# A change to a kernel

A Trainium2 kernel in raw Bass for eight cores. Each change is traced through the code before it is run; then its result is given, and at the end why.

## The inputs

From the reference program:

~~~python
kernel_name = 'mk_recurrent_d1_jaxref_r8_1d55e1'
_drawn_inputs = setup_inputs
def setup_inputs(seed: int=0):
    np.random.seed(seed)
    _w = jnp.asarray
    def _L0_attn_setup():
        import jax, jax.numpy as jnp
        import numpy as np
        B, L, D, H = (2, 256, 128, 16)
        Dh = D // H
        key = jax.random.key(seed)
        kx, kq, kk, kv, ko = jax.random.split(key, 5)
        scale = 1.0 / np.sqrt(D)
        return {'x': jax.random.normal(kx, (B, L, D), dtype=jnp.float32), 'Wq': jax.random.normal(kq, (D, H, Dh), dtype=jnp.float32) * scale, 'Wk': jax.random.normal(kk, (D, H, Dh), dtype=jnp.float32) * scale, 'Wv': jax.random.normal(kv, (D, H, Dh), dtype=jnp.float32) * scale, 'Wout': jax.random.normal(ko, (H, Dh, D), dtype=jnp.float32) * (1.0 / np.sqrt(D))}
    _L0_attn_in = _L0_attn_setup()
    def _L0_ffn_setup():
        import jax, jax.numpy as jnp
        import numpy as np
        DIM = 128
        HIDDEN = 384
        SCALE = 1.0 / 127.0
        def _dequant(w_int, dtype):
            return w_int.astype(dtype) * jnp.asarray(SCALE, dtype)
        key = jax.random.key(seed)
        k_x, k_g, k_u, k_d = jax.random.split(key, 4)
        x = jax.random.normal(k_x, (4, 256, DIM), dtype=jnp.float32)
        w_gate = jax.random.randint(k_g, (HIDDEN, DIM), -127, 128, dtype=jnp.int32)
        w_up = jax.random.randint(k_u, (HIDDEN, DIM), -127, 128, dtype=jnp.int32)
        w_down = jax.random.randint(k_d, (DIM, HIDDEN), -127, 128, dtype=jnp.int32)
        return {'x': x, 'w_gate': w_gate, 'w_up': w_up, 'w_down': w_down}
    _L0_ffn_in = _L0_ffn_setup()
    _d = {'L0_attn_x': _L0_attn_in['x'], 'L0_attn_Wq': _L0_attn_in['Wq'], 'L0_attn_Wk': _L0_attn_in['Wk'], 'L0_attn_Wv': _L0_attn_in['Wv'], 'L0_attn_Wout': _L0_attn_in['Wout'], 'L0_ffn_w_gate': _L0_ffn_in['w_gate'], 'L0_ffn_w_up': _L0_ffn_in['w_up'], 'L0_ffn_w_down': _L0_ffn_in['w_down']}
    _x0 = _d['L0_attn_x']
    _d['L0_attn_x'] = jax.random.normal(jax.random.fold_in(jax.random.key(seed), 1), (16, 512, 128), dtype=_x0.dtype)
    del _x0
    return _d
def setup_inputs(seed=0):
    import zlib
    import numpy as np
    out = dict(_drawn_inputs(seed))
    spreads = {}
    factors = {}
    for name, (base, spread) in spreads.items():
        noise = np.random.default_rng([zlib.crc32(name.encode()), seed]).standard_normal(out[name].shape)
        drawn = base * np.exp(spread * noise) if base else spread * noise
        out[name] = jnp.asarray(drawn.astype(out[name].dtype))
    for name, factor in factors.items():
        out[name] = (out[name] * factor).astype(out[name].dtype)
    return out
~~~

## The kernel

This version passes the check below. Parts that the changes do not touch are left out, as marked.

~~~python
from contextlib import ExitStack
import concourse.bass as bass
from concourse import mybir
F32 = mybir.dt.float32
BF16 = mybir.dt.bfloat16
I32 = mybir.dt.int32
ACT = mybir.ActivationFunctionType
ALU = mybir.AluOpType
AXIS_X = mybir.AxisListType.X
CORES = 8
BATCHES, L, D, H = 16, 512, 128, 16
NB = BATCHES // CORES
E = D // H
HID = 384
T = L // 128
HC = HID // 128
SL = H // 2
QUARTERS = 4
N_Q = NB * QUARTERS
PAIRS = [(0, 0), (0, 1), (1, 0), (1, 1), (0, 2), (2, 0)]
MAX_ROW, MAX_STEP = 6, 32
G = 64
GROUPS = L // G
MASKED = -3.0e38
TWO_ONES = 1.0019378662109375
SCALE = 1.0 / 127.0
EPS = 1e-5
NEWTON = 3
WARM_UP = 8
TILES = [([7], slice(7, 8)), ([6, 0], slice(6, 8)), ([5, 1], slice(5, 8, 2)), ([4, 2], slice(4, 8, 3)), ([3], slice(3, 4))]
N_T = len(TILES)
PASS2 = [[(0, 0, 0)], [(1, 0, 0)], [(0, 1, 0), (0, 3, 384)], [(1, 1, 0), (1, 3, 384)], [(0, 2, 0), (1, 2, 256)]]
UNITS = 2 * len(PASS2)
MASKS = 7
MASKS_FOR = (2, 6, 7, 6)
STEPS = 10
BEHIND = 8
ATTEND_AT = {7: (0, 0, L), 11: (1, 128, L), 13: (3, 384, L), 14: (2, 256, L)}
ATTEND_LAST = {9: (0, 0, L), 11: (1, 128, L), 13: (3, 384, L), 14: (2, 256, L)}
def start1(n):
    return STEPS * n
def start2(n):
    return start1(n + 1) + BEHIND
LAST = start2(N_Q - 1) + 24
NORMS = [(half, 0, T) for half in range(2 * NB - 1)] + [(2 * NB - 1, 0, T // 2), (2 * NB - 1, T // 2, T)]
OUTS = [(b, 0, T) for b in range(NB - 1)] + [(NB - 1, 0, T // 2), (NB - 1, T // 2, T)]
O_EV_AT = {start2(2 * half + 1) + (14 if t1 == T else 11): p for p, (half, t0, t1) in enumerate(NORMS)}
BEFORE = [(("xT", 0), "m"), (("qk", 0, 0), "a0"), (("qk", 0, 1), "a1"), (("gate", 0, 0), "s0"), (("up", 0, 0), "s1"),
          (("gate", 0, 1), "o"), (("xT", 1), "m"), (("qk", 1, 0), "b0"), (("qk", 1, 1), "b1"), (("up", 0, 1), "m")]
FILL = [(("gate", 0, 2), "s0"), (("up", 0, 2), "s1"), (("v", 0), "o"), (("v", 1), "m"),
        (("gate", 1, 0), "s0"), (("up", 1, 0), "s1"), (("gate", 1, 1), "o"), (("up", 1, 1), "m"),
        (("gate", 1, 2), "s0"), (("up", 1, 2), "s1"), (("down", 0), "o")]
def make_jobs():
    at = {}
    for step, job in enumerate(FILL):
        at.setdefault(step, []).append(job)
    for n in range(N_Q):
        at.setdefault(start1(n + 1) + 1, []).append((("max", n), "m"))
    at.setdefault(start1(2) + 5, []).append((("down", 1), "m"))
    for p, (half, t0, t1) in enumerate(NORMS):
        k = start2(2 * half + 1)
        if t1 - t0 == T:
            at.setdefault(k + 16, []).append((("o_nat", p), "m"))
        else:
            at.setdefault(k + 16 if t0 else k + 12, []).append((("o_nat", p), "a0" if t0 else "m"))
    for q, (b, t0, t1) in enumerate(OUTS):
        k = start2(QUARTERS * (b + 1) - 1)
        if t1 - t0 == T:
            at.setdefault(k + 18, []).append((("oT", q), "m"))
            at.setdefault(k + 20, []).append((("out", q), "m"))
        else:
            at.setdefault(k + 18 if t0 else k + 15, []).append((("oT", q), "a0" if t0 else "m"))
            at.setdefault(k + 19 if t0 else k + 17, []).append((("out", q), "a0" if t0 else "m"))
    return at
JOBS = make_jobs()
ORDER = BEFORE + [job for step in sorted(JOBS) for job in JOBS[step]]
BANK = dict(ORDER)
TURNS = {bank: [name for name, b in ORDER if b == bank] for bank in ("m", "a0", "a1", "b0", "b1", "s0", "s1", "o")}
FIRST = {name for name, _ in BEFORE + FILL}
def build(nc, x, wq, wk, wv, wout, wg, wu, wd, out):
    ctx = ExitStack()
    with ctx:
        def sb(name, shape, dt=F32):
            return ctx.enter_context(nc.sbuf_tensor(name, shape, dt))
        def pb(name, banks=1):
            return ctx.enter_context(nc.psum_tensor(name, [128, banks, 512], F32))
        def sem(name):
            return ctx.enter_context(nc.semaphore(name))
# ... lines 89 to 93 left out
        ident, ident_b = sb("ident", [128, 128]), sb("ident_b", [128, 128], BF16)
        diag_f, diag = sb("diag_f", [128, G]), sb("diag", [128, 2, G], BF16)
        spare = sb("spare", [128, 2])
        x_nat = [sb(f"x_nat{b}", [128, T, D]) for b in range(NB)]
        x_hat = [sb(f"x_hat{b}", [128, T, D]) for b in range(NB)]
        xT = [sb(f"xT{b}", [128, L]) for b in range(NB)]
# ... lines 100 to 102 left out
        parts = [sb(f"parts{b}", [128, 2, 3, L], BF16) for b in range(NB)]
        rest = [sb(f"rest{b}", [128, 2, L]) for b in range(NB)]
        stack = [sb(f"stack{b}", [128, 2 * SL, L], BF16) for b in range(NB)]
# ... lines 106 to 109 left out
        probs = [sb(f"probs{n}", [128, UNITS, L]) for n in range(2)]
        o_ev = [sb(f"o_ev{n}", [128, L]) for n in range(2)]
        rden = [sb(f"rden{n}", [128, T, 8]) for n in range(2)]
        o_norm = [sb(f"o_norm{b}", [128, T, 2, 8, E]) for b in range(NB)]
        oT = [sb(f"oT{b}", [128, L]) for b in range(NB)]
# ... lines 115 to 117 left out
        g_out = [sb(f"g_out{b}", [128, L]) for b in range(NB)]
        y_sb = [sb(f"y_sb{b}", [128, L]) for b in range(NB)]
        s1 = [pb(f"s1_{n}", 2) for n in range(2)]
        s2 = [pb(f"s2_{n}") for n in range(2)]
        ov_bank, m_bank = pb("ov"), pb("mb")
        ov = ov_bank[:, 0, :]
        bank = {"a0": s1[0][:, 0, :], "a1": s1[0][:, 1, :], "b0": s1[1][:, 0, :], "b1": s1[1][:, 1, :],
                "s0": s2[0][:, 0, :], "s1": s2[1][:, 0, :], "o": ov, "m": m_bank[:, 0, :]}
        x_in, x1_in, w_qk, w_gu, w_v, w_d, w_o = (sem(n) for n in ("x_in", "x1_in", "w_qk", "w_gu", "w_v", "w_d", "w_o"))
        ident_set, ident_ready, identb_ready, diag_ready = (sem(n) for n in ("ident_set", "ident_ready", "identb_ready", "diag_ready"))
        q_set, k_set = [sem(f"q_set{b}") for b in range(NB)], [sem(f"k_set{b}") for b in range(NB)]
# ... lines 129 to 131 left out
        xhat = [sem(f"xhat{b}_ready") for b in range(NB)]
        xT_out = sem("xT_out")
        hi_out, mid_out, r1_done, lo_done = (sem(n) for n in ("hi_out", "mid_out", "r1_done", "lo_done"))
        stack_in = [sem(f"stack_in{b}") for b in range(NB)]
        s1_full, s1_red = sem("s1_full"), sem("s1_red")
        nm_ready, mT_out, m_in = sem("nm_ready"), sem("mT_out"), [sem(f"m_in{n}") for n in range(2)]
        s2_full, exp_done, masked, pv_done, ov_out = (sem(n) for n in ("s2_full", "exp_done", "masked", "pv_done", "ov_out"))
        silu_done, up_out, h_done, tf_done, g_done = (sem(n) for n in ("silu_done", "up_out", "h_done", "tf_done", "g_done"))
        rden_done, on_ready, oT_out, sg_done, y_done, stored = (
            sem(n) for n in ("rden_done", "on_ready", "oT_out", "sg_done", "y_done", "stored"))
        full = {n: sem(f"{n}_full") for n in ("xT", "qk", "v", "gate", "up", "down", "max", "o_nat", "oT", "out")}
        def number(name):
            kind, b, c = (*name, 0)[:3]
            return {"qk": 2 * b + c, "gate": HC * b + c, "up": HC * b + c}.get(kind, b) + 1
        def await_full(eng, name):
            eng.wait_ge(full[name[0]], number(name))
            return bank[BANK[name]]
        def read_out(name):
            return {"xT": xT_out, "qk": r1_done, "v": v_out, "gate": silu_done, "up": up_out, "down": g_done,
                    "max": mT_out, "o_nat": on_ready, "oT": oT_out, "out": sg_done}[name[0]], number(name)
        def tokens(t, b):
            return t[b].rearrange("(t p) d -> p t d", p=128)
        def step_of_pass2(k):
            n, i = divmod(k - start2(0), STEPS)
            return (n, i) if 0 <= n < N_Q and i < UNITS else None
        pitch, parts_pitch = 2 * SL * L, 6 * L
        def spread(eng, b, pair):
            i, j = PAIRS[pair]
            src = bass.AP(parts[b], i * L, [[parts_pitch, 128], [(3 + j - i) * L, 2], [1, L]])
            dst = bass.AP(stack[b], pair * pitch, [[8 * pitch, 16], [L, 2 * SL], [1, L]])
            eng.dma_start(dst, src).then_inc(stack_in[b], 16)
        def blocks_of(b, u):
            return stack[b][:, u::2, :].bitcast(F32)
        block = ctx.enter_context(nc.Block())
        @block.sync
        def _(sp):
            sp.dma_start(x_nat[0][:, :, :], tokens(x, 0)).then_inc(x_in, 16)
            sp.dma_start(wqk_sb[0][:, :], wq[:, :]).then_inc(w_qk, 16)
            sp.dma_start(wqk_sb[1][:, :], wk[:, :]).then_inc(w_qk, 16)
            sp.dma_start(x_nat[1][:, :, :], tokens(x, 1)).then_inc(x1_in, 16)
            for b in range(NB):
                sp.wait_ge(q_set[b], 1)
                sp.wait_ge(k_set[b], 1)
                for pairs, ready in (((0,), hi_out), ((1, 2, 3), mid_out), ((4, 5), lo_done)):
                    sp.wait_ge(ready, 2 * b + 2)
                    for pair in pairs:
                        spread(sp, b, pair)
            def send_max(n):
                b, g = divmod(n, QUARTERS)
                sp.wait_ge(mT_out, n + 1)
                for d in range(2):
                    dst = bass.AP(stack[b], MAX_ROW * pitch + 2 * (2 * g + d) * L, [[MAX_STEP * pitch, 4], [G, GROUPS], [1, G]])
                    src = bass.AP(mT_sb, (n % 2) * 128 + d * G, [[256, 4 * GROUPS], [1, G]])
                    sp.dma_start(dst, src).then_inc(m_in[n % 2], 16)
            def store(q):
                b, t0, t1 = OUTS[q]
                sp.wait_ge(y_done, q + 1)
                sp.dma_start(tokens(out, b)[:, t0:t1, :],
                             y_sb[b][:, :].rearrange("p (t d) -> p t d", t=T)[:, t0:t1, :]).then_inc(stored, 16)
            for n in range(N_Q):
                send_max(n)
                if n == 6:
                    store(0)
            for q in range(1, len(OUTS)):
                store(q)
            sp.wait_ge(stored, 16 * len(OUTS))
        @block.gpsimd
        def _(pool):
# ... lines 200 to 226 left out
            def hidden(b, c):
                n = HC * b + c + 1
                pool.wait_ge(silu_done, n)
                pool.wait_ge(up_out, n)
                nc.gpsimd.tensor_tensor(hT[b][:, c, :], hT[b][:, c, :], gate_s[b][:, c, :], ALU.mult).then_inc(h_done, 1)
            def mask(n, r):
                pool.wait_ge(exp_done, UNITS * n + 2 * r + 2)
                pair = probs[n % 2][:, 2 * r:2 * r + 2, :].rearrange("p u (n c) -> p u n c", c=128)
                if r < 2:
                    blocks = [pair[:, :, 0, :]]
                elif r < 4:
                    blocks = [pair[:, 0, 0::3, :], pair[:, 1, 0::3, :]]
                else:
                    blocks = [pair[:, :, :, :].rearrange("p u n c -> p (u n) c")[:, 0::2, :]]
                for part in blocks:
                    nc.gpsimd.affine_select(out=part, in_=part, compare_op=ALU.is_ge, fill=0.0, base=0,
                                            pattern=[[0, part.shape[1]], [1, 128]],
                                            channel_multiplier=-1).then_inc(masked, 1)
# ... lines 245 to 248 left out
            for b in range(NB):
                for c in range(HC):
                    hidden(b, c)
            for k in range(LAST):
                at = step_of_pass2(k)
                if at and at[1] % 2:
                    mask(at[0], at[1] // 2)
        @block.scalar
        def _(act):
            def copy(dst, src):
                return nc.scalar.activation(dst, src, ACT.Copy)
            act.dma_start(wg_int[:, :], wg[:, :]).then_inc(w_gu, 16)
            act.dma_start(wu_int[:, :], wu[:, :]).then_inc(w_gu, 16)
            act.dma_start(wv_sb[:, :], wv[:, :]).then_inc(w_v, 16)
            act.dma_start(wd_int[:, :, :], wd.rearrange("(c p) d -> p c d", p=128)).then_inc(w_d, 16)
# ... lines 264 to 266 left out
            def high(b, u):
                copy(parts[b][:, u, 0, :], await_full(act, ("qk", b, u))).then_inc(hi_out, 1)
            def middle(b, u):
                act.wait_ge(r1_done, 2 * b + u + 1)
                copy(parts[b][:, u, 1, :], rest[b][:, u, :]).then_inc(mid_out, 1)
# ... lines 272 to 293 left out
            def exponent(n, i):
                m = UNITS * n + i
                if i == 0 and n >= 2:
                    act.wait_ge(pv_done, T * (n - 1))
                act.wait_ge(s2_full, m + 1)
                nc.scalar.activation(probs[n % 2][:, i, :], s2[m % 2][:, 0, :], ACT.Exp,
                                     scale=float(E) ** -0.5).then_inc(exp_done, 1)
            read(("xT", 0))
            act.wait_ge(w_gu, 32)
            nc.scalar.activation(wg_f[:, :], wg_int[:, :], ACT.Copy, scale=SCALE)
            nc.scalar.activation(wu_f[:, :], wu_int[:, :], ACT.Copy, scale=SCALE).then_inc(gu_scaled, 1)
            high(0, 0)
            high(0, 1)
            middle(0, 0)
            middle(0, 1)
            read(("xT", 1))
            read(("gate", 0, 0))
            read(("up", 0, 0))
            high(1, 0)
            high(1, 1)
            read(("gate", 0, 1))
            middle(1, 0)
            middle(1, 1)
            read(("up", 0, 1))
            act.wait_ge(w_d, 16)
            nc.scalar.activation(wd_f[:, :, :], wd_int[:, :, :], ACT.Copy, scale=SCALE).then_inc(wd_scaled, 1)
            act.wait_ge(w_o, 16)
            nc.scalar.activation(wo_sb[:, :], wo_nat[:, :], ACT.Copy, scale=0.5).then_inc(wo_scaled, 1)
            for k in range(LAST):
                at = step_of_pass2(k)
                if at:
                    exponent(*at)
                for name, _ in JOBS.get(k, []):
                    read(name)
                if k in O_EV_AT:
                    p = O_EV_AT[k]
                    half, t0, t1 = NORMS[p]
                    act.wait_ge(pv_done, 2 * T * half + T + t1)
                    if half >= 2:
                        act.wait_ge(full["o_nat"], half - 1)
                    copy(o_ev[half % 2][:, 128 * t0:128 * t1], ov[:, 128 * t0:128 * t1]).then_inc(ov_out, 1)
        @block.vector
        def _(dve):
            nc.vector.memset(blocks_of(0, 0), 0.0).then_inc(q_set[0], 1)
# ... lines 338 to 343 left out
            def normalise(b):
                for t in range(T):
                    last = nc.vector.bn_stats(stats[b][:, t, :], x_nat[b][:, t, :])
                chained(last)
                for t in range(T):
                    last = nc.vector.bn_aggr(moments[b][:, t, :], stats[b][:, t, :])
                chained(last)
                v, y, w = var_e[b], rstd[b], newt[b]
                chained(nc.vector.tensor_scalar(v[:, :], moments[b][:, :, 1], EPS, None, ALU.add))
                chained(nc.vector.tensor_scalar(y[:, :].bitcast(I32), v[:, :].bitcast(I32),
                                                -0.5, float(0x5F3759DF), ALU.mult, ALU.add))
                for _ in range(NEWTON):
                    chained(nc.vector.tensor_tensor(w[:, :], y[:, :], y[:, :], ALU.mult))
                    chained(nc.vector.scalar_tensor_tensor(w[:, :], w[:, :], -0.5, v[:, :], ALU.mult, ALU.mult))
                    chained(nc.vector.scalar_tensor_tensor(y[:, :], w[:, :], 1.5, y[:, :], ALU.add, ALU.mult))
                for t in range(T):
                    nc.vector.tensor_scalar(x_hat[b][:, t, :], x_nat[b][:, t, :], moments[b][:, t, 0:1], y[:, t:t + 1],
                                            ALU.subtract, ALU.mult).then_inc(xhat[b], 1)
            dve.wait_ge(x_in, 16)
            normalise(0)
            dve.wait_ge(x1_in, 16)
            normalise(1)
            def reduce_tile(n, t):
                m = N_T * n + t
                dve.wait_ge(s1_full, m + 1)
                if t == 0 and n >= 2:
                    dve.wait_ge(nm_ready, 2 * (n - 1))
                col = 0
                for group in TILES[t][0]:
                    width = G * (group + 1)
                    last = nc.vector.tensor_reduce(rowmax[:, n % 2, :, group], s1[m % 2][:, :, col:col + width],
                                                   AXIS_X, ALU.max)
                    col += width
                last.then_inc(s1_red, 1)
            def split_max(n):
                dve.wait_ge(s1_red, N_T * (n + 1))
                if n >= 2:
                    dve.wait_ge(full["max"], n - 1)
                nc.vector.tensor_scalar(negmax[:, n % 2, :, 0, :], rowmax[:, n % 2], -1.0, None, ALU.mult).then_inc(nm_ready, 1)
                dve.wait_ge(nm_ready, 2 * n + 1)
                nc.vector.scalar_tensor_tensor(negmax[:, n % 2, :, 1, :], rowmax[:, n % 2], -1.0, negmax[:, n % 2, :, 0, :],
                                               ALU.mult, ALU.subtract).then_inc(nm_ready, 1)
            def split_r1(b, u):
                src = await_full(dve, ("qk", b, u))
                dve.wait_ge(hi_out, 2 * b + u + 1)
                nc.vector.tensor_tensor(rest[b][:, u, :], src, parts[b][:, u, 0, :], ALU.subtract).then_inc(r1_done, 1)
            def split_lo(b, u):
                dve.wait_ge(mid_out, 2 * b + u + 1)
                nc.vector.tensor_tensor(parts[b][:, u, 2, :], rest[b][:, u, :], parts[b][:, u, 1, :],
                                        ALU.subtract).then_inc(lo_done, 1)
            def read(name):
                kind = name[0]
                if kind == "max":
                    n = name[1]
                    src = await_full(dve, name)
                    if n >= 2:
# ... lines 400 to 403 left out
                    dve.wait_ge(tf_done, name[1] + 1)
                    nc.vector.scalar_tensor_tensor(g_out[name[1]][:, :], tanh_f[:, :], 1.0, src,
                                                   ALU.add, ALU.mult).then_inc(g_done, 1)
                elif kind == "o_nat":
                    p = name[1]
                    half, t0, t1 = NORMS[p]
                    b, f = divmod(half, 2)
# ... lines 411 to 428 left out
                for split in (split_r1, split_lo):
                    for u in range(2):
                        split(b, u)
            for k in range(LAST):
                n, i = divmod(k, STEPS)
                if i == 0 and 1 <= n <= N_Q:
                    split_max(n - 1)
                if n < N_Q and i % 2 == 0:
                    reduce_tile(n, i // 2)
                for name, _ in JOBS.get(k - 1, []) if k else []:
                    read(name)
        @block.tensor
        def _(pe):
            mm = nc.tensor.matmul
            def transposes(name, dst, tile, t0=0, t1=T, ready=None):
                for t in range(t0, t1):
                    if ready is not None:
                        pe.wait_ge(ready, t + 1)
                    last = nc.tensor.transpose(dst[:, 128 * t:128 * t + 128], tile(t), ident[:, :])
                last.then_inc(full[name[0]], 1)
            def make(name):
                kind, b = name[0], name[1]
                where = BANK[name]
                dst = bank[where]
                turn = TURNS[where].index(name)
                if turn and (TURNS[where][turn - 1] not in FIRST or name in FIRST or where == "m"):
                    pe.wait_ge(*read_out(TURNS[where][turn - 1]))
                elif turn:
                    pe.wait_ge(s1_red, N_T * N_Q)
                if kind == "xT":
                    pe.wait_ge(ident_ready, 1)
                    transposes(name, dst, lambda t: x_hat[b][:, t, :], ready=xhat[b])
# ... lines 461 to 481 left out
                            last = mm(dst[:, 128 * t:128 * t + 128], hT[b][:, c, 128 * t:128 * t + 128], wd_f[:, c, :],
                                      start=c == 0, stop=c == HC - 1)
                    last.then_inc(full[kind], 1)
                elif kind == "max":
                    n = name[1]
                    pe.wait_ge(identb_ready, 1)
                    pe.wait_ge(nm_ready, 2 * n + 2)
                    mm(dst[0:32, 0:128], negmax[:, n % 2].rearrange("p s a g -> p (s a g)"), ident_b[:, :],
                       start=True, stop=True).then_inc(full[kind], 1)
                elif kind == "o_nat":
                    half, t0, t1 = NORMS[name[1]]
                    pe.wait_ge(ov_out, name[1] + 1)
                    transposes(name, dst, lambda t: o_ev[half % 2][:, 128 * t:128 * t + 128], t0, t1)
# ... lines 495 to 506 left out
            def pass1(n, t):
                b, g = divmod(n, QUARTERS)
                m = N_T * n + t
                if n == 0 and t == 0:
                    pe.wait_ge(identb_ready, 1)
                    pe.wait_ge(diag_ready, 2)
                    pe.wait_ge(r1_done, 2)
                if n == 0 and t == 1:
                    pe.wait_ge(r1_done, 4)
                if g == 0 and t == 0:
                    pe.wait_ge(stack_in[b], 16 * len(PAIRS))
                if m >= 2:
                    pe.wait_ge(s1_red, m - 1)
                groups, chunks = TILES[t]
                col = 0
                for group in groups:
# ... lines 523 to 538 left out
            def pass2(n, i):
                r, side = divmod(i, 2)
                b, g = divmod(n, QUARTERS)
                m = UNITS * n + i
                if m < 2:
                    pe.wait_ge(*read_out(TURNS[("s0", "s1")[m]][-1]))
                if i == 0:
                    pe.wait_ge(m_in[n % 2], 32 * (n // 2 + 1))
                if m >= 2:
                    pe.wait_ge(exp_done, m - 1)
                rows = slice(G * side, G * side + G)
                for d, j, col in PASS2[r]:
                    slot = 2 * g + d
                    for h in range(2):
                        last = mm(s2[m % 2][G * h:G * h + G, 0, col:col + L - 128 * j],
                                  stack[b][rows, 2 * slot + 1, 128 * j + G * h:128 * j + G * h + G],
                                  stack[b][rows, 2 * slot, 128 * j:L], start=True, stop=True)
                last.then_inc(s2_full, 1)
            def attend(n, j, q0, q1):
                b, g = divmod(n, QUARTERS)
                f, sub = divmod(g, 2)
                if j == 0 and g == 0:
                    pe.wait_ge(v_out, b + 1)
                if j == 0 and n == 0:
                    pe.wait_ge(*read_out(TURNS["o"][-1]))
                if j == 0 and sub == 0 and n:
                    pe.wait_ge(ov_out, n // 2)
                pe.wait_ge(masked, MASKS * n + MASKS_FOR[j])
                for c in range(4):
                    d, side = divmod(c, 2)
                    r, col = {0: (d, 0), 1: (2 + d, 0), 2: (4, 256 * d), 3: (2 + d, 384)}[j]
                    col += q0 - 128 * j
                    last = mm(ov[32 * c:32 * c + 32, q0:q1], v_cols[b][:, j, f, sub, c, :],
                              probs[n % 2][:, 2 * r + side, col:col + q1 - q0],
                              start=sub == 0 and j == 0, stop=sub == 1 and j == 2, skip_group_check=True)
                if q1 == L:
                    last.then_inc(pv_done, 1)
            pe.wait_ge(ident_ready, 1)
            for _ in range(WARM_UP):
                mm(ov[:, 0:128], ident[:, :], ident[:, :], start=True, stop=True)
            for name, _ in BEFORE:
                make(name)
            for k in range(LAST):
                n, i = divmod(k, STEPS)
                if n < N_Q and i % 2 == 0:
                    pass1(n, i // 2)
                at = step_of_pass2(k)
                if at:
                    pass2(*at)
                for n in range(N_Q):
                    attend_at = ATTEND_LAST if n == N_Q - 1 else ATTEND_AT
                    if k - start2(n) in attend_at:
                        attend(n, *attend_at[k - start2(n)])
                for name, _ in JOBS.get(k, []):
                    make(name)
_INS = ["L0_attn_x", "L0_attn_Wq", "L0_attn_Wk", "L0_attn_Wv", "L0_attn_Wout",
        "L0_ffn_w_gate", "L0_ffn_w_up", "L0_ffn_w_down"]
def kernel(**inputs):
    import concourse.bacc as _bacc
    import numpy as _np
    from concourse import mybir as _mybir
    from concourse.bass_utils import run_bass_kernel_spmd as _run
    def by_slot(w):
        return w.reshape(D, 2, 2, 2, 2, E).transpose(0, 3, 5, 1, 4, 2).reshape(D, D)
    a = {name: _np.asarray(inputs[name]) for name in _INS}
    laid = {
        "wq": by_slot(a["L0_attn_Wq"]), "wk": by_slot(a["L0_attn_Wk"]), "wv": a["L0_attn_Wv"].reshape(D, D),
# ... lines 606 to 612 left out
    args = [nc.dram_tensor(f"in_{name}", maps[0][f"in_{name}"].shape, _mybir.dt.from_np(maps[0][f"in_{name}"].dtype),
                           kind="ExternalInput").ap() for name in ("x", *laid)]
    args.append(nc.dram_tensor("y", (NB, L, D), _mybir.dt.float32, kind="ExternalOutput").ap())
# ... lines 616 to 619 left out
~~~

## The check

Each version is built for the chip and then run in the instruction-level simulator with its race detector on. The run must end, and the outputs must be finite and agree with the reference within bounds. A version can fail by a data race, a semaphore race, a deadlock, NaN or inf, wrong values, a read of memory that it has not written, or a refusal by the build. The simulator fills memory that was never written with NaN and refuses most reads of bytes that still belong to an earlier tile.

## Change 1, to the kernel above

~~~diff
--- before.py
+++ after.py
@@ -26,57 +26,61 @@
 SCALE = 1.0 / 127.0
 EPS = 1e-5
 NEWTON = 3
-WARM_UP = 8
+WARM_UP = 18
+RING = 3
 TILES = [([7], slice(7, 8)), ([6, 0], slice(6, 8)), ([5, 1], slice(5, 8, 2)), ([4, 2], slice(4, 8, 3)), ([3], slice(3, 4))]
 N_T = len(TILES)
 PASS2 = [[(0, 0, 0)], [(1, 0, 0)], [(0, 1, 0), (0, 3, 384)], [(1, 1, 0), (1, 3, 384)], [(0, 2, 0), (1, 2, 256)]]
 UNITS = 2 * len(PASS2)
 MASKS = 7
 MASKS_FOR = (2, 6, 7, 6)
-STEPS = 10
-BEHIND = 8
-ATTEND_AT = {7: (0, 0, L), 11: (1, 128, L), 13: (3, 384, L), 14: (2, 256, L)}
-ATTEND_LAST = {9: (0, 0, L), 11: (1, 128, L), 13: (3, 384, L), 14: (2, 256, L)}
-def start1(n):
-    return STEPS * n
-def start2(n):
-    return start1(n + 1) + BEHIND
-LAST = start2(N_Q - 1) + 24
+ATTENDS = [(0, 0, L), (1, 128, L), (3, 384, L), (2, 256, L)]
+N_A = len(ATTENDS)
 NORMS = [(half, 0, T) for half in range(2 * NB - 1)] + [(2 * NB - 1, 0, T // 2), (2 * NB - 1, T // 2, T)]
 OUTS = [(b, 0, T) for b in range(NB - 1)] + [(NB - 1, 0, T // 2), (NB - 1, T // 2, T)]
-O_EV_AT = {start2(2 * half + 1) + (14 if t1 == T else 11): p for p, (half, t0, t1) in enumerate(NORMS)}
-BEFORE = [(("xT", 0), "m"), (("qk", 0, 0), "a0"), (("qk", 0, 1), "a1"), (("gate", 0, 0), "s0"), (("up", 0, 0), "s1"),
-          (("gate", 0, 1), "o"), (("xT", 1), "m"), (("qk", 1, 0), "b0"), (("qk", 1, 1), "b1"), (("up", 0, 1), "m")]
-FILL = [(("gate", 0, 2), "s0"), (("up", 0, 2), "s1"), (("v", 0), "o"), (("v", 1), "m"),
-        (("gate", 1, 0), "s0"), (("up", 1, 0), "s1"), (("gate", 1, 1), "o"), (("up", 1, 1), "m"),
-        (("gate", 1, 2), "s0"), (("up", 1, 2), "s1"), (("down", 0), "o")]
-def make_jobs():
-    at = {}
-    for step, job in enumerate(FILL):
-        at.setdefault(step, []).append(job)
-    for n in range(N_Q):
-        at.setdefault(start1(n + 1) + 1, []).append((("max", n), "m"))
-    at.setdefault(start1(2) + 5, []).append((("down", 1), "m"))
-    for p, (half, t0, t1) in enumerate(NORMS):
-        k = start2(2 * half + 1)
-        if t1 - t0 == T:
-            at.setdefault(k + 16, []).append((("o_nat", p), "m"))
+HEAD = """xT0 q0@a0 k0@a1 gate0.0 up0.0 gate0.1@o xT1 q1@b0 k1@b1 up0.1 gate0.2 up0.2@o"""
+BODY = """
+row v0 gate1.0 row up1.0@o gate1.1 row up1.1 row gate1.2 up1.2@o row v1
+row mx row down0 row row down1 row key key
+row key key mx row key key row key key at row key key row key key at
+row key key at mx row key at key row key key at row key key row key key at
+row key key at mx row key at key ev row key key on at row key key row key key at
+row key key at mx row key at key row key key at row key key row key key at
+row key key at mx row key at key ev row key key on at row oT key key row out key key at
+row key key at mx row key at key row key key at row key key row key key at
+key key at mx key at key ev key key on at key key key key at
+key key at key at key key key at key key at ev on@b0 at oT@b1 at ev out@b0 on@a0 oT@a1 out@a0
+"""
+def parse(text, count):
+    for word in text.split():
+        word, _, where = word.partition("@")
+        kind = word.rstrip("0123456789.")
+        if len(kind) < len(word):
+            b, _, c = word[len(kind):].partition(".")
+            name = ("qk", int(b), "qk".index(kind)) if kind in "qk" else (kind, int(b), int(c)) if c else (kind, int(b))
         else:
-            at.setdefault(k + 16 if t0 else k + 12, []).append((("o_nat", p), "a0" if t0 else "m"))
-    for q, (b, t0, t1) in enumerate(OUTS):
-        k = start2(QUARTERS * (b + 1) - 1)
-        if t1 - t0 == T:
-            at.setdefault(k + 18, []).append((("oT", q), "m"))
-            at.setdefault(k + 20, []).append((("out", q), "m"))
-        else:
-            at.setdefault(k + 18 if t0 else k + 15, []).append((("oT", q), "a0" if t0 else "m"))
-            at.setdefault(k + 19 if t0 else k + 17, []).append((("out", q), "a0" if t0 else "m"))
-    return at
-JOBS = make_jobs()
-ORDER = BEFORE + [job for step in sorted(JOBS) for job in JOBS[step]]
-BANK = dict(ORDER)
-TURNS = {bank: [name for name, b in ORDER if b == bank] for bank in ("m", "a0", "a1", "b0", "b1", "s0", "s1", "o")}
-FIRST = {name for name, _ in BEFORE + FILL}
+            name = (kind, count.setdefault(kind, 0))
+            count[kind] += 1
+        if kind == "row":
+            where = "ab"[name[1] % 2]
+        yield name, where or ("" if kind in ("at", "ev") else "r")
+COUNT = {}
+BEFORE = list(parse(HEAD, COUNT))
+ORDER = list(parse(BODY, COUNT))
+LAST_P1 = max(k for k, (name, _) in enumerate(ORDER) if name[0] == "row")
+def make_banks():
+    bank_of, before, last, turn = {}, {}, {}, 0
+    for name, where in BEFORE + ORDER:
+        if not where:
+            continue
+        if where == "r":
+            where, turn = f"r{turn % RING}", turn + 1
+        bank_of[name] = where
+        before[name] = [last[w] for w in ((where + "0", where + "1") if name[0] == "row" else (where,)) if w in last]
+        for w in ((where + "0", where + "1") if name[0] == "row" else (where,)):
+            last[w] = name
+    return bank_of, before, last
+BANK, IN_BANK_BEFORE, LAST_IN_BANK = make_banks()
 def build(nc, x, wq, wk, wv, wout, wg, wu, wd, out):
     ctx = ExitStack()
     with ctx:
@@ -118,11 +122,11 @@
         g_out = [sb(f"g_out{b}", [128, L]) for b in range(NB)]
         y_sb = [sb(f"y_sb{b}", [128, L]) for b in range(NB)]
         s1 = [pb(f"s1_{n}", 2) for n in range(2)]
-        s2 = [pb(f"s2_{n}") for n in range(2)]
-        ov_bank, m_bank = pb("ov"), pb("mb")
+        s2 = [pb(f"s2_{n}") for n in range(RING)]
+        ov_bank = pb("ov")
         ov = ov_bank[:, 0, :]
         bank = {"a0": s1[0][:, 0, :], "a1": s1[0][:, 1, :], "b0": s1[1][:, 0, :], "b1": s1[1][:, 1, :],
-                "s0": s2[0][:, 0, :], "s1": s2[1][:, 0, :], "o": ov, "m": m_bank[:, 0, :]}
+                "o": ov, **{f"r{n}": s2[n][:, 0, :] for n in range(RING)}}
         x_in, x1_in, w_qk, w_gu, w_v, w_d, w_o = (sem(n) for n in ("x_in", "x1_in", "w_qk", "w_gu", "w_v", "w_d", "w_o"))
         ident_set, ident_ready, identb_ready, diag_ready = (sem(n) for n in ("ident_set", "ident_ready", "identb_ready", "diag_ready"))
         q_set, k_set = [sem(f"q_set{b}") for b in range(NB)], [sem(f"k_set{b}") for b in range(NB)]
@@ -132,14 +136,14 @@
         xhat = [sem(f"xhat{b}_ready") for b in range(NB)]
         xT_out = sem("xT_out")
         hi_out, mid_out, r1_done, lo_done = (sem(n) for n in ("hi_out", "mid_out", "r1_done", "lo_done"))
-        stack_in = [sem(f"stack_in{b}") for b in range(NB)]
+        stack_in = [[sem(f"stack_in{b}_{half}") for half in range(2)] for b in range(NB)]
         s1_full, s1_red = sem("s1_full"), sem("s1_red")
         nm_ready, mT_out, m_in = sem("nm_ready"), sem("mT_out"), [sem(f"m_in{n}") for n in range(2)]
         s2_full, exp_done, masked, pv_done, ov_out = (sem(n) for n in ("s2_full", "exp_done", "masked", "pv_done", "ov_out"))
         silu_done, up_out, h_done, tf_done, g_done = (sem(n) for n in ("silu_done", "up_out", "h_done", "tf_done", "g_done"))
         rden_done, on_ready, oT_out, sg_done, y_done, stored = (
             sem(n) for n in ("rden_done", "on_ready", "oT_out", "sg_done", "y_done", "stored"))
-        full = {n: sem(f"{n}_full") for n in ("xT", "qk", "v", "gate", "up", "down", "max", "o_nat", "oT", "out")}
+        full = {n: sem(f"{n}_full") for n in ("xT", "qk", "v", "gate", "up", "down", "mx", "on", "oT", "out")}
         def number(name):
             kind, b, c = (*name, 0)[:3]
             return {"qk": 2 * b + c, "gate": HC * b + c, "up": HC * b + c}.get(kind, b) + 1
@@ -148,34 +152,33 @@
             return bank[BANK[name]]
         def read_out(name):
             return {"xT": xT_out, "qk": r1_done, "v": v_out, "gate": silu_done, "up": up_out, "down": g_done,
-                    "max": mT_out, "o_nat": on_ready, "oT": oT_out, "out": sg_done}[name[0]], number(name)
+                    "mx": mT_out, "on": on_ready, "oT": oT_out, "out": sg_done, "row": s1_red, "key": exp_done}[name[0]], number(name)
         def tokens(t, b):
             return t[b].rearrange("(t p) d -> p t d", p=128)
-        def step_of_pass2(k):
-            n, i = divmod(k - start2(0), STEPS)
-            return (n, i) if 0 <= n < N_Q and i < UNITS else None
+        def attends_until(half, t1):
+            return N_A * (2 * half + 1) + max(i for i, (_, q0, _) in enumerate(ATTENDS) if q0 < 128 * t1) + 1
         pitch, parts_pitch = 2 * SL * L, 6 * L
-        def spread(eng, b, pair):
+        def spread(eng, b, half, pair):
             i, j = PAIRS[pair]
-            src = bass.AP(parts[b], i * L, [[parts_pitch, 128], [(3 + j - i) * L, 2], [1, L]])
-            dst = bass.AP(stack[b], pair * pitch, [[8 * pitch, 16], [L, 2 * SL], [1, L]])
-            eng.dma_start(dst, src).then_inc(stack_in[b], 16)
+            src = bass.AP(parts[b], 64 * half * parts_pitch + i * L, [[parts_pitch, 64], [(3 + j - i) * L, 2], [1, L]])
+            dst = bass.AP(stack[b], pair * pitch + SL * half * L, [[8 * pitch, 16], [L, SL], [1, L]])
+            eng.dma_start(dst, src).then_inc(stack_in[b][half], 16)
         def blocks_of(b, u):
             return stack[b][:, u::2, :].bitcast(F32)
         block = ctx.enter_context(nc.Block())
         @block.sync
         def _(sp):
-            sp.dma_start(x_nat[0][:, :, :], tokens(x, 0)).then_inc(x_in, 16)
+            sp.dma_start(x_nat[0][:, 0:T // 2, :], tokens(x, 0)[:, 0:T // 2, :]).then_inc(x_in, 16)
             sp.dma_start(wqk_sb[0][:, :], wq[:, :]).then_inc(w_qk, 16)
             sp.dma_start(wqk_sb[1][:, :], wk[:, :]).then_inc(w_qk, 16)
             sp.dma_start(x_nat[1][:, :, :], tokens(x, 1)).then_inc(x1_in, 16)
-            for b in range(NB):
+            def spread_half(b, half):
                 sp.wait_ge(q_set[b], 1)
                 sp.wait_ge(k_set[b], 1)
                 for pairs, ready in (((0,), hi_out), ((1, 2, 3), mid_out), ((4, 5), lo_done)):
                     sp.wait_ge(ready, 2 * b + 2)
                     for pair in pairs:
-                        spread(sp, b, pair)
+                        spread(sp, b, half, pair)
             def send_max(n):
                 b, g = divmod(n, QUARTERS)
                 sp.wait_ge(mT_out, n + 1)
@@ -188,8 +191,13 @@
                 sp.wait_ge(y_done, q + 1)
                 sp.dma_start(tokens(out, b)[:, t0:t1, :],
                              y_sb[b][:, :].rearrange("p (t d) -> p t d", t=T)[:, t0:t1, :]).then_inc(stored, 16)
+            spread_half(0, 0)
+            spread_half(0, 1)
+            spread_half(1, 0)
             for n in range(N_Q):
                 send_max(n)
+                if n == 0:
+                    spread_half(1, 1)
                 if n == 6:
                     store(0)
             for q in range(1, len(OUTS)):
@@ -249,14 +257,14 @@
             for b in range(NB):
                 for c in range(HC):
                     hidden(b, c)
-            for k in range(LAST):
-                at = step_of_pass2(k)
-                if at and at[1] % 2:
-                    mask(at[0], at[1] // 2)
+            for n in range(N_Q):
+                for r in range(len(PASS2)):
+                    mask(n, r)
         @block.scalar
         def _(act):
             def copy(dst, src):
                 return nc.scalar.activation(dst, src, ACT.Copy)
+            act.dma_start(x_nat[0][:, T // 2:T, :], tokens(x, 0)[:, T // 2:T, :]).then_inc(x_in, 16)
             act.dma_start(wg_int[:, :], wg[:, :]).then_inc(w_gu, 16)
             act.dma_start(wu_int[:, :], wu[:, :]).then_inc(w_gu, 16)
             act.dma_start(wv_sb[:, :], wv[:, :]).then_inc(w_v, 16)
@@ -294,44 +302,44 @@
             def exponent(n, i):
                 m = UNITS * n + i
                 if i == 0 and n >= 2:
-                    act.wait_ge(pv_done, T * (n - 1))
+                    act.wait_ge(pv_done, N_A * (n - 1))
                 act.wait_ge(s2_full, m + 1)
-                nc.scalar.activation(probs[n % 2][:, i, :], s2[m % 2][:, 0, :], ACT.Exp,
+                nc.scalar.activation(probs[n % 2][:, i, :], bank[BANK["key", m]], ACT.Exp,
                                      scale=float(E) ** -0.5).then_inc(exp_done, 1)
-            read(("xT", 0))
             act.wait_ge(w_gu, 32)
             nc.scalar.activation(wg_f[:, :], wg_int[:, :], ACT.Copy, scale=SCALE)
             nc.scalar.activation(wu_f[:, :], wu_int[:, :], ACT.Copy, scale=SCALE).then_inc(gu_scaled, 1)
+            read(("xT", 0))
             high(0, 0)
             high(0, 1)
             middle(0, 0)
             middle(0, 1)
-            read(("xT", 1))
             read(("gate", 0, 0))
             read(("up", 0, 0))
+            read(("xT", 1))
+            read(("gate", 0, 1))
             high(1, 0)
             high(1, 1)
-            read(("gate", 0, 1))
             middle(1, 0)
             middle(1, 1)
             read(("up", 0, 1))
+            read(("gate", 0, 2))
+            read(("up", 0, 2))
             act.wait_ge(w_d, 16)
             nc.scalar.activation(wd_f[:, :, :], wd_int[:, :, :], ACT.Copy, scale=SCALE).then_inc(wd_scaled, 1)
             act.wait_ge(w_o, 16)
             nc.scalar.activation(wo_sb[:, :], wo_nat[:, :], ACT.Copy, scale=0.5).then_inc(wo_scaled, 1)
-            for k in range(LAST):
-                at = step_of_pass2(k)
-                if at:
-                    exponent(*at)
-                for name, _ in JOBS.get(k, []):
+            for name, _ in ORDER:
+                if name[0] == "key":
+                    exponent(*divmod(name[1], UNITS))
+                elif name[0] == "ev":
+                    half, t0, t1 = NORMS[name[1]]
+                    act.wait_ge(pv_done, attends_until(half, t1))
+                    if half >= 2:
+                        act.wait_ge(full["on"], half - 1)
+                    copy(o_ev[half % 2][:, 128 * t0:128 * t1], ov[:, 128 * t0:128 * t1]).then_inc(ov_out, 1)
+                else:
                     read(name)
-                if k in O_EV_AT:
-                    p = O_EV_AT[k]
-                    half, t0, t1 = NORMS[p]
-                    act.wait_ge(pv_done, 2 * T * half + T + t1)
-                    if half >= 2:
-                        act.wait_ge(full["o_nat"], half - 1)
-                    copy(o_ev[half % 2][:, 128 * t0:128 * t1], ov[:, 128 * t0:128 * t1]).then_inc(ov_out, 1)
         @block.vector
         def _(dve):
             nc.vector.memset(blocks_of(0, 0), 0.0).then_inc(q_set[0], 1)
@@ -359,7 +367,7 @@
                 for t in range(T):
                     nc.vector.tensor_scalar(x_hat[b][:, t, :], x_nat[b][:, t, :], moments[b][:, t, 0:1], y[:, t:t + 1],
                                             ALU.subtract, ALU.mult).then_inc(xhat[b], 1)
-            dve.wait_ge(x_in, 16)
+            dve.wait_ge(x_in, 32)
             normalise(0)
             dve.wait_ge(x1_in, 16)
             normalise(1)
@@ -378,7 +386,7 @@
             def split_max(n):
                 dve.wait_ge(s1_red, N_T * (n + 1))
                 if n >= 2:
-                    dve.wait_ge(full["max"], n - 1)
+                    dve.wait_ge(full["mx"], n - 1)
                 nc.vector.tensor_scalar(negmax[:, n % 2, :, 0, :], rowmax[:, n % 2], -1.0, None, ALU.mult).then_inc(nm_ready, 1)
                 dve.wait_ge(nm_ready, 2 * n + 1)
                 nc.vector.scalar_tensor_tensor(negmax[:, n % 2, :, 1, :], rowmax[:, n % 2], -1.0, negmax[:, n % 2, :, 0, :],
@@ -393,7 +401,7 @@
                                         ALU.subtract).then_inc(lo_done, 1)
             def read(name):
                 kind = name[0]
-                if kind == "max":
+                if kind == "mx":
                     n = name[1]
                     src = await_full(dve, name)
                     if n >= 2:
@@ -404,7 +412,7 @@
                     dve.wait_ge(tf_done, name[1] + 1)
                     nc.vector.scalar_tensor_tensor(g_out[name[1]][:, :], tanh_f[:, :], 1.0, src,
                                                    ALU.add, ALU.mult).then_inc(g_done, 1)
-                elif kind == "o_nat":
+                elif kind == "on":
                     p = name[1]
                     half, t0, t1 = NORMS[p]
                     b, f = divmod(half, 2)
@@ -429,14 +437,19 @@
                 for split in (split_r1, split_lo):
                     for u in range(2):
                         split(b, u)
-            for k in range(LAST):
-                n, i = divmod(k, STEPS)
-                if i == 0 and 1 <= n <= N_Q:
-                    split_max(n - 1)
-                if n < N_Q and i % 2 == 0:
-                    reduce_tile(n, i // 2)
-                for name, _ in JOBS.get(k - 1, []) if k else []:
-                    read(name)
+            made = []
+            for k, (name, _) in enumerate(ORDER):
+                if name[0] == "row":
+                    n, t = divmod(name[1], N_T)
+                    reduce_tile(n, t)
+                    if t == N_T - 1:
+                        split_max(n)
+                else:
+                    made.append(name)
+                if name[0] == "row" or k > LAST_P1:
+                    for name in made:
+                        read(name)
+                    made = []
         @block.tensor
         def _(pe):
             mm = nc.tensor.matmul
@@ -446,15 +459,13 @@
                         pe.wait_ge(ready, t + 1)
                     last = nc.tensor.transpose(dst[:, 128 * t:128 * t + 128], tile(t), ident[:, :])
                 last.then_inc(full[name[0]], 1)
+            def await_free(name):
+                for held in IN_BANK_BEFORE[name]:
+                    pe.wait_ge(*read_out(held))
             def make(name):
                 kind, b = name[0], name[1]
-                where = BANK[name]
-                dst = bank[where]
-                turn = TURNS[where].index(name)
-                if turn and (TURNS[where][turn - 1] not in FIRST or name in FIRST or where == "m"):
-                    pe.wait_ge(*read_out(TURNS[where][turn - 1]))
-                elif turn:
-                    pe.wait_ge(s1_red, N_T * N_Q)
+                dst = bank[BANK[name]]
+                await_free(name)
                 if kind == "xT":
                     pe.wait_ge(ident_ready, 1)
                     transposes(name, dst, lambda t: x_hat[b][:, t, :], ready=xhat[b])
@@ -482,13 +493,13 @@
                             last = mm(dst[:, 128 * t:128 * t + 128], hT[b][:, c, 128 * t:128 * t + 128], wd_f[:, c, :],
                                       start=c == 0, stop=c == HC - 1)
                     last.then_inc(full[kind], 1)
-                elif kind == "max":
+                elif kind == "mx":
                     n = name[1]
                     pe.wait_ge(identb_ready, 1)
                     pe.wait_ge(nm_ready, 2 * n + 2)
                     mm(dst[0:32, 0:128], negmax[:, n % 2].rearrange("p s a g -> p (s a g)"), ident_b[:, :],
                        start=True, stop=True).then_inc(full[kind], 1)
-                elif kind == "o_nat":
+                elif kind == "on":
                     half, t0, t1 = NORMS[name[1]]
                     pe.wait_ge(ov_out, name[1] + 1)
                     transposes(name, dst, lambda t: o_ev[half % 2][:, 128 * t:128 * t + 128], t0, t1)
@@ -507,16 +518,12 @@
             def pass1(n, t):
                 b, g = divmod(n, QUARTERS)
                 m = N_T * n + t
-                if n == 0 and t == 0:
+                if m == 0:
                     pe.wait_ge(identb_ready, 1)
                     pe.wait_ge(diag_ready, 2)
-                    pe.wait_ge(r1_done, 2)
-                if n == 0 and t == 1:
-                    pe.wait_ge(r1_done, 4)
-                if g == 0 and t == 0:
-                    pe.wait_ge(stack_in[b], 16 * len(PAIRS))
-                if m >= 2:
-                    pe.wait_ge(s1_red, m - 1)
+                if g % 2 == 0 and t == 0:
+                    pe.wait_ge(stack_in[b][g // 2], 16 * len(PAIRS))
+                await_free(("row", m))
                 groups, chunks = TILES[t]
                 col = 0
                 for group in groups:
@@ -540,28 +547,27 @@
                 r, side = divmod(i, 2)
                 b, g = divmod(n, QUARTERS)
                 m = UNITS * n + i
-                if m < 2:
-                    pe.wait_ge(*read_out(TURNS[("s0", "s1")[m]][-1]))
                 if i == 0:
                     pe.wait_ge(m_in[n % 2], 32 * (n // 2 + 1))
-                if m >= 2:
-                    pe.wait_ge(exp_done, m - 1)
+                await_free(("key", m))
+                dst = bank[BANK["key", m]]
                 rows = slice(G * side, G * side + G)
                 for d, j, col in PASS2[r]:
                     slot = 2 * g + d
                     for h in range(2):
-                        last = mm(s2[m % 2][G * h:G * h + G, 0, col:col + L - 128 * j],
+                        last = mm(dst[G * h:G * h + G, col:col + L - 128 * j],
                                   stack[b][rows, 2 * slot + 1, 128 * j + G * h:128 * j + G * h + G],
                                   stack[b][rows, 2 * slot, 128 * j:L], start=True, stop=True)
                 last.then_inc(s2_full, 1)
-            def attend(n, j, q0, q1):
+            def attend(n, i):
+                j, q0, q1 = ATTENDS[i]
                 b, g = divmod(n, QUARTERS)
                 f, sub = divmod(g, 2)
-                if j == 0 and g == 0:
+                if i == 0 and g == 0:
                     pe.wait_ge(v_out, b + 1)
-                if j == 0 and n == 0:
-                    pe.wait_ge(*read_out(TURNS["o"][-1]))
-                if j == 0 and sub == 0 and n:
+                if i == 0 and n == 0:
+                    pe.wait_ge(*read_out(LAST_IN_BANK["o"]))
+                if i == 0 and sub == 0 and n:
                     pe.wait_ge(ov_out, n // 2)
                 pe.wait_ge(masked, MASKS * n + MASKS_FOR[j])
                 for c in range(4):
@@ -571,25 +577,22 @@
                     last = mm(ov[32 * c:32 * c + 32, q0:q1], v_cols[b][:, j, f, sub, c, :],
                               probs[n % 2][:, 2 * r + side, col:col + q1 - q0],
                               start=sub == 0 and j == 0, stop=sub == 1 and j == 2, skip_group_check=True)
-                if q1 == L:
-                    last.then_inc(pv_done, 1)
+                last.then_inc(pv_done, 1)
             pe.wait_ge(ident_ready, 1)
+            halves = ident[:, :].bitcast(BF16)
             for _ in range(WARM_UP):
-                mm(ov[:, 0:128], ident[:, :], ident[:, :], start=True, stop=True)
+                mm(ov[:, 0:256], halves[:, 0:128], halves, start=True, stop=True)
             for name, _ in BEFORE:
                 make(name)
-            for k in range(LAST):
-                n, i = divmod(k, STEPS)
-                if n < N_Q and i % 2 == 0:
-                    pass1(n, i // 2)
-                at = step_of_pass2(k)
-                if at:
-                    pass2(*at)
-                for n in range(N_Q):
-                    attend_at = ATTEND_LAST if n == N_Q - 1 else ATTEND_AT
-                    if k - start2(n) in attend_at:
-                        attend(n, *attend_at[k - start2(n)])
-                for name, _ in JOBS.get(k, []):
+            for name, _ in ORDER:
+                if name[0] == "row":
+                    pass1(*divmod(name[1], N_T))
+                elif name[0] == "key":
+                    pass2(*divmod(name[1], UNITS))
+                elif name[0] == "at":
+                    n, i = divmod(name[1], N_A)
+                    attend(n, i)
+                elif name[0] != "ev":
                     make(name)
 _INS = ["L0_attn_x", "L0_attn_Wq", "L0_attn_Wk", "L0_attn_Wv", "L0_attn_Wout",
         "L0_ffn_w_gate", "L0_ffn_w_up", "L0_ffn_w_down"]
@@ -599,7 +602,7 @@
     from concourse import mybir as _mybir
     from concourse.bass_utils import run_bass_kernel_spmd as _run
     def by_slot(w):
-        return w.reshape(D, 2, 2, 2, 2, E).transpose(0, 3, 5, 1, 4, 2).reshape(D, D)
+        return w.reshape(D, 2, 2, 2, 2, E).transpose(0, 1, 3, 5, 4, 2).reshape(D, D)
     a = {name: _np.asarray(inputs[name]) for name in _INS}
     laid = {
         "wq": by_slot(a["L0_attn_Wq"]), "wk": by_slot(a["L0_attn_Wk"]), "wv": a["L0_attn_Wv"].reshape(D, D),
~~~

### Trace

1. The hunks, in order.
- Constants: `WARM_UP` becomes 18 and `RING = 3`. The step tables give way to `HEAD`/`BODY`, `parse`, `make_banks`, `IN_BANK_BEFORE` and `LAST_IN_BANK`.
- PSUM: `s2` becomes three banks and `m_bank` goes.
- `stack_in` is split by half; `max`/`o_nat` become `mx`/`on`; `read_out` gains `row` and `key`.
- `spread` moves 64 partitions per DMA. `x_nat[0]` loads in two pieces, on sync and scalar. SP order becomes halves (0,0), (0,1), (1,0), `send_max(0)`, (1,1).
- ACT, DVE and PE loop over `ORDER`; Pool loops over `n` and `r`. `pv_done` rises once per attend.
- `await_free` replaces the bank waits; the warm-up uses a BF16 view of `ident`; `by_slot` is permuted.

2. Banks: `s1` takes 2 x 2, `s2` 3, `ov` 1. That makes 8, the PSUM total the Trainium skill gives.

3. Is the layout consistent? The new column of `wq` is a1*64 + a3*32 + e*4 + a4*2 + a2. Half `a1` is partitions 64*half onward, 16 (a3,e) groups of 4 slots. `dst` starts at `SL * half * L`, block 8*half, which is slot 4*half; 64 x 2 source rows match 16 x 8 destination rows. Slot remains a1*4+a4*2+a2 and the row remains 8*(a3,e)+pair. `pass1` waits `stack_in[b][g // 2]` for 96 at g = 0 and 2; six DMAs of 16 per half supply it. Consistent.

4. Does the text hold the right counts? Rows: 5 on each of the first eight lines, 40 in all. Keys: 2, then 10 on each of seven lines (72), then 8, giving 80. Attends: 2, then 4 on six lines (26), then 6, giving 32. `mx` 8, `on` 5, `ev` 5, `oT` 3, `out` 3. These match `N_Q*N_T`, `N_Q*UNITS`, `N_Q*N_A`, `NORMS` and `OUTS`. In `parse`, `q0` becomes `("qk",0,0)`, and `gate0.0` has the true string `"0"` as `c`.

5. Ring, first trips. xT0 r0, gate0.0 r1, up0.0 r2, xT1 r0 (waits `xT_out` 1), up0.1 r1 (`silu_done` 1), gate0.2 r2 (`up_out` 1), v0 r0 (`xT_out` 2), gate1.0 r1. The `o` bank holds gate0.1, up0.2, up1.0, up1.2. ACT reads gate00, up00, xT1, gate01 in an order PE can feed.
Row 0 waits `r1_done` 1 and 2 through `("qk",0,0)` and `("qk",0,1)`, and row 1 waits 3 and 4, so the deleted `r1_done` waits survive. Row m then waits `s1_red` m-1.

6. DVE reads a made name only after the next row. Can PE need such a read before making that row? key0 waits mx0, read after row 6; key1 waits down0, read after row 7; key2 waits down1, read after row 9, which PE has already made. On the seventh line `oT key key row out`: the second key waits `on_ready` 2, read after the row before oT; `out` waits `oT_out`, with another row between. After row 39, `k > LAST_P1` reads each name at once. No cycle is visible.

7. Attend against masks, with keys made before each: at0 needs keys 0-3 and 8 are made; at3 needs 10 and 15 are made; at4 needs 14 and 18 are made. At the end at28 needs 74 with 78 made, at29 needs 78 with 80, at31 needs 80 with 80.
`exponent(2,0)` waits `pv_done` 4; key 20 is made after at3. `exponent(7,0)` waits 24; key 70 follows at23. `probs` reuse is therefore ordered after all four attends of n-2.

8. Evacuation of `ov`: ev0 follows at7, and `attends_until(0,4)` is 4+4 = 8. ev1 has 16, ev2 has 24. For ev3, q0 < 256 holds for i = 0, 1, so it waits 30, and at29 is the thirtieth. Can at30 then write bank `ov` while ACT reads it? The Trainium skill's PSUM page calls such overlap a collision even at disjoint columns. PE's order is `ev on@b0 at`, and `on` executes `pe.wait_ge(ov_out, name[1] + 1)`, 4, before at30. ev4 waits 32, after the last attend. at8, at16 and at24 wait `ov_out` 1, 2, 3, each issued earlier by ACT.

9. Final banks: on3 in b0 and oT1 in b1 wait `s1_red` 40 (row 39); on4 in a0 and oT2 in a1 wait 39 (row 38); out1 waits on3's `on_ready`, out2 waits on4's. All owned in turn.

10. Is `m_in` ambiguous? Four sends share each semaphore. mx2 is made after key 0 has waited `m_in[0]` 32; mx3 comes after key 10; mx7 is made before key 70 and after key 50. Each full count therefore arrives before PE makes the next same-parity `mx`. SP's `store(0)` precedes `send_max(7)`, but out0 is made before mx7, so that wait can be met. `x_in` is waited at 32, both loads whole.

11. WAR on `tanh_f`: it is one buffer for both downs. Previously down1 was made after the first attend had waited `g_done` 1, because down0 was last in bank `o`. Now `LAST_IN_BANK["o"]` is up1.2, and down1 (r2, after v1) gains no printed wait on `g_done`. What holds ACT's second tanh until DVE has read the first? ACT's `down` branch is among the left-out lines of `read`, so this cannot be closed here. It would be a data race only if that branch has no wait of its own.

12. Other operands: `halves` is [128,256] BF16, holding 0 and 1.0 from a completed `ident`. The output is [128,256] fp32, 1 KiB within one bank, legal and finite. Exponent reads `bank[BANK["key", m]]`, all 512 columns of which PASS2 writes (384+128, 256+256). ACT's and DVE's `read` now also meet `row`, `key`, `at` and `ev`; their earlier job lists already held kinds each had to ignore, though parts of the branches are left out.

13. Weighing: layout, counts, ring ownership and wait cycles close on the printed lines. The riskiest printed access is at30 into `ov` beside ev3, closed by `pe.wait_ge(ov_out, name[1] + 1)`. The remaining doubt is the unseen `tanh_f` reuse, a possible race rather than a shown one. The forecast is that the version should pass.

Verdict before the run: it passes the check (chance of passing: 77 in 100).

### Result

The version passed the check.

## Why change 1 passed

A near version deadlocked:

~~~text
DeadlockException: Deadlock detected!
simulate(): machine quiescent with 51 timeline(s) still parked — deadlock:
  core 0 I-110: parked on SemWait { wait: SyncWait { sync_type: semaphore, id: 135, ant_name: Some("mT_out"), wait_mode: sem_ge_imm, wait_value: Some(4), wait_reg: None }, receive_overhead_ns: 0 }
  core 0 I-1308: parked on SemWait { wait: SyncWait { sync_type: semaphore, id: 142, ant_name: Some("ov_out"), wait_mode: sem_ge_imm, wait_value: Some(1), wait_reg: None }, receive_overhead_ns: 29 }
[cut]
~~~

From that version to this one:

~~~diff
--- before.py
+++ after.py
@@ -44,10 +44,10 @@
 row mx row down0 row row down1 row key key
 row key key mx row key key row key key at row key key row key key at
+row key key at mx row key at key row key key at row key key row key key at
 row key key at mx row key at key ev row key key on at row key key row key key at
 row key key at mx row key at key row key key at row key key row key key at
 row key key at mx row key at key ev row key key on at row oT key key row out key key at
 row key key at mx row key at key row key key at row key key row key key at
-row key key at mx row key at key ev row key key on at row key key row key key at
-key key at mx key at key key key at key key key key at
+key key at mx key at key ev key key on at key key key key at
 key key at key at key key key at key key at ev on@b0 at oT@b1 at ev out@b0 on@a0 oT@a1 out@a0
 """
~~~

Each `ev` stands in `BODY`, and ACT and PE both walk that one order. ACT's wait is `act.wait_ge(pv_done, attends_until(half, t1))`, and `pv_done` rises once per attend. For half 0 the count is 4 × 1 + 4 = 8.

In the passing text the third line of `BODY` holds at0 and at1, the added line holds at2 to at5, and the next line reaches at6 and at7 before `ev`. Eight attends are therefore issued before PE comes to `on`, which executes `pe.wait_ge(ov_out, name[1] + 1)`, that is 1.

The near version lacks that added line. Its first `ev` follows at3, so only 4 attends precede it. ACT needs 8, while PE stops at on0 for ACT's copy, with at4 and later behind it. The message fits: I-1308 is parked on `ov_out` at 1, likely on0. I-110 waits for `mT_out` 4, SP's `send_max(3)`: three `mx` precede that `on` and the fourth comes after it. The engines are not printed, and the ACT wait falls in the cut part.

The rule comes from the code: the attends that an `ev` counts must precede, in PE's order, the `on` that waits for it. Later `ev` words have 16, 24, 30 and 32 attends before them, exactly their counts.

The trace in hindsight. No step on which the verdict rests is false. One list in step 12 is too wide if it is read for each engine: of the four new names ACT's `read` meets only `row` and `at`, because `key` and `ev` have branches of their own, and DVE's `read` meets `key`, `at` and `ev` but not `row`. Step 8 decided it: "ev0 follows at7" against a count of 8, with ev1 at 16, ev2 at 24, ev3 at 30 and ev4 at 32, all of which recount. Step 13 ranked at30 beside ev3 as the riskiest access; the near run shows that the first `ev` was the place that actually broke. Step 11 rested on left-out lines: the result settles that the check reports no race on `tanh_f`, though not which line orders it, and nothing about a chip. Step 12 rested partly on unseen branches of `read`; the pass settles that they take the new names.

To carry over. When a step schedule becomes a hand-written order shared by several engines, count for each evacuation the producers placed before it, and compare with its wait value and with the consumer that blocks the producing engine.
